# A change to a kernel

A Trainium2 kernel in raw Bass. Each change is traced through the code before it is run; then its result is given, and at the end why.

## The inputs

From the reference program:

~~~python
kernel_name = 'mk_hybrid_d1_jaxref_r8_a47c65'
~~~

The reference program's inputs, by name, type and shape:

~~~text
L0_attn_a_hidden_states: float32 [2, 512, 256]
L0_attn_a_w_qkv: float32 [768, 256]
L0_attn_a_b_qkv: float32 [768]
L0_attn_a_w_out: float32 [256, 256]
L0_attn_a_b_out: float32 [256]
L0_attn_b_q_kernel: float32 [16, 256, 128]
L0_attn_b_kv_kernel: float32 [2, 8, 256, 128]
L0_attn_b_out_kernel: float32 [16, 128, 256]
L0_attn_b_q_norm_scale: float32 [128]
L0_attn_b_k_norm_scale: float32 [128]
L0_ffn_wg_router: float32 [32, 256]
L0_ffn_w_gate: float32 [32, 256, 176]
L0_ffn_w_up: float32 [32, 256, 176]
L0_ffn_w_down: float32 [32, 176, 256]
L0_ffn_ws_gate: float32 [256, 352]
L0_ffn_ws_up: float32 [256, 352]
L0_ffn_ws_down: float32 [352, 256]
~~~

## The kernel

This version passes the check below. Parts that the changes do not touch are left out, as marked.

~~~python
from contextlib import ExitStack
import concourse.bass as bass
import numpy as np
from concourse import mybir
ALU = mybir.AluOpType
ACT = mybir.ActivationFunctionType
F32 = mybir.dt.float32
F32R = mybir.dt.float32r
BF16 = mybir.dt.bfloat16
I32 = mybir.dt.int32
U16 = mybir.dt.uint16
U32 = mybir.dt.uint32
X = mybir.AxisListType.X
P = 128
D = 256
DC = D // P
TOK = 1024
TILES = TOK // P
BATCHES = 2
BT = TILES // BATCHES
SEQ = BT * P
E = 32
TOP_K = 6
F_EXP = 176
F_SH = 352
CAP = 2 * (TOK * TOP_K // E)
SLOTS = E * CAP
# ... lines 28 to 31 left out
ROW = 320
ID = D + E
SPARE = ST * P
# ... lines 35 to 38 left out
GU = 2 * F_EXP
EW = DC * GU + 2 * D
# ... lines 41 to 49 stand in the diff
WINDOW = 128
assert WINDOW == P
QKV_B = (NQ + 2 * NKV) * HD
WB = QKV_B - 4 * HD
PIECE = 1024
PIECES = -(-WB // PIECE) + 1
CH = 4
K_CHUNKS = NKV // CH
# ... lines 58 to 61 left out
T_STEP = [3, 4, 4, 5, 6, 7]
SCALE_B = 0.08838834764831845
EPS_LN = 1e-5
EPS_RMS = 1e-6
MASKED = -1e30
OVER = 21504
# ... lines 68 to 73 stand in the diff
        self.engine, self.sem, self.base, self.n = engine, sem, base, 0
    def did(self, instruction):
        self.n += 1
        return instruction.then_inc(self.sem, 1)
    def wait(self):
        self.engine.wait_ge(self.sem, self.base + self.n)
def program(nc, x_in, w_qkv_a, b_qkv_a, w_out_a, b_out_a, w_qkv_b, w_out_b, q_scale, k_scale, w_router,
            w_shared, w_gate_up, w_down, identity_in, before_in, rope_in, mask_in, slot_rows, expert_out, out):
    with ExitStack() as ctx:
        token_rows = nc.dram_tensor("token_rows", (SLOTS, ROW), F32, kind="Internal").ap()
        sums_0 = [t[0:TOK + SPARE, :] for t in (slot_rows, expert_out)]
        sums_1 = [nc.dram_tensor(f"sums_{k}", (TOK + SPARE, D), F32, kind="Internal").ap()
                  for k in ("even", "odd")]
        def sb(name, shape, dt=F32):
            return ctx.enter_context(nc.sbuf_tensor(name, shape, dt))
        def sem(name):
            return ctx.enter_context(nc.semaphore(name))
        x_tok = sb("x_tok", [P, TILES, D])
        xn = sb("xn", [P, TILES, ROW])
# ... lines 93 to 96 left out
        raw = sb("raw", [P, 2, EW])
        identity = sb("identity", [P, P])
        before = sb("before", [P, 2, P], BF16)
        mask = sb("mask", [P, 2, HD])
        wr = sb("wr", [P, DC, E])
        route = sb("route", [P, 4, BT, E])
        b_qkv_sb = sb("b_qkv_sb", [P, 6])
        stats = sb("stats", [P, TILES, 6])
        mean_var = sb("mean_var", [P, TILES, 2])
        rstd = sb("rstd", [P, 3, NQ])
        row_rstd = sb("row_rstd", [P, 3, BT])
# ... lines 108 to 114 left out
        small = sb("small", [P, 3, TILES])
        turn = sb("turn", [P, 1])
        pool_turn = sb("pool_turn", [P, 1])
        top = sb("top", [P, TILES, 8])
# ... lines 119 to 127 left out
        w_raw_b, _ = part(0, DC * QKV_B)
        qT, at = part(0, 2, NQ, P)
        kT, at = part(at, 3, NKV, P)
        v_b, at = part(at, 3, NKV * HD)
        s_b, at = part(at, 2, 2, 2 * P)
        tables, at = part(at, 4, BT, HD)
        p_b, at = part(at, 2, 2, 2 * P)
        pT_b, at = part(at, 2, 2, 2 * P)
        encT, at = part(at, NQ, P)
        roped_01, at = part(at, 2, CH, HD)
        squares, at = part(at, 2, CH * HD)
        rope_a, at = part(at, 2, CH, HD)
        rope_b, at = part(at, 2, CH, HD)
# ... lines 141 to 143 left out
        rope_raw, at = part(8192, 2, BT, HD)
        scales_raw, at = part(at, 4, HD)
        w_raw_a, at = part(8192, DC, 3 * D)
        w_out_a_sb, at = part(at, DC, D)
        qkT, at = part(at, 2 * DC, SEQ)
        v_a, at = part(at, BT, D)
        p_a, at = part(at, 2, SEQ)
        pT_a, at = part(at, BT, SEQ)
        ctxT, at = part(at, DC, SEQ)
        b_out_sb, at = part(at, D)
        at = 11264
        gated, at = part(at, 2, SEQ)
        hid, at = part(at, 2, SEQ)
        yT, at = part(at, DC, TOK)
        odd_sums = yT.rearrange("p c n -> p (c n)").rearrange("p (i d) -> p i d", i=TILES)
        rows_in, at = part(at, 2, ST, ROW)
        rows_out, at = part(at, 2, ST, D)
        gate_sb, at = part(at, 2, F_EXP)
# ... lines 162 to 168 stand in the diff
        full_top = sb("full_top", [P, 8 * ROUNDS])
        full_ids = sb("full_ids", [P, 8 * ROUNDS], I32)
        full_count = sb("full_count", [P, 1], I32)
        top_ids = sb("top_ids", [P, TILES, 8], U32)
        slot_ids = sb("slot_ids", [P, TILES, TOP_K], U32)
# ... lines 174 to 179 left out
        bank = [ctx.enter_context(nc.psum_tensor(f"bank{k}", [P, 512], F32)) for k in range(8)]
        x_loaded = sem("x_loaded")
        made = sem("made")
# ... lines 183 to 188 left out
        sent = sem("sent")
        routed_exp = sem("routed_exp")
# ... lines 191 to 210 left out
        bb = phase("b", "step xn xnT xhi xlo whi wlo tab proj sq rotated sum rk rot krot t_mm t v"
                        " s_mm max exp p pt_mm pt e_mm e o_mm x")
        block = ctx.enter_context(nc.Block())
        def split(t, n):
            return t.rearrange("p (c n) -> p c n", c=n)
        def rsqrt_step(k, steps, value, eps, scale, n, work):
            v, y, t = (work[:, m, 0:n] for m in (2, 0, 1))
            steps.wait()
            if k == 0:
                op = nc.vector.tensor_scalar(v, value, scale, eps, ALU.mult, ALU.add)
            elif k == 1:
                op = nc.vector.tensor_scalar(t.bitcast(I32), v.bitcast(I32), 1, None,
                                             ALU.logical_shift_right)
            elif k == 2:
                op = nc.vector.tensor_scalar(y.bitcast(I32), t.bitcast(I32), -1.0, RSQRT_MAGIC,
                                             ALU.mult, ALU.add)
            elif k % 3 == 0:
                op = nc.vector.scalar_tensor_tensor(t, v, -0.5, y, ALU.mult, ALU.mult)
            elif k % 3 == 1:
                op = nc.vector.tensor_tensor(t, t, y, ALU.mult)
# ... lines 231 to 248 stand in the diff
            for _ in normalising(*what, **where):
# ... lines 250 to 257 stand in the diff
        def matmul3(out, hi, lo, rhs_hi, rhs_lo, start, stop):
            nc.tensor.matmul(out, hi, rhs_lo, start=start, stop=False)
# ... lines 260 to 272 left out
        (wf_hi, wf_lo), at = places(2, 0, SW)
        (h_hi, h_lo), at = places(2, at, SEQ)
        (we_hi, we_lo), at = places(2, at, EW)
        (xe_hi, xe_lo), at = places(2, at, DC, MAIN)
        (he_hi, he_lo), at = places(2, at, 2, P)
        assert at <= DC * WB
        def shared_loads(sp, s, first=0, end=SHT):
# ... lines 280 to 285 left out
        def expert_traffic(sp, layer, sums):
# ... lines 287 to 328 left out
            def third_tile(j, first=False):
                sp.wait_ge(s["ewlo"], E - 1 if first else j + E)
                e = sp.value_load(full_ids[0:1, bass.ds(j, 1)], min_val=0, max_val=E - 1)
                sp.dma_start(raw[:, 1, 0:DC * GU],
                             w_gate_up[bass.ds(e, 1)].rearrange("o p n -> p (o n)")).then_inc(s["more"], 16)
                sp.wait_ge(s["edlo"], E - 1 if first else j + E)
                sp.dma_start(raw[0:F_HALF, 1, DC * GU:EW],
                             w_down[bass.ds(e, 1)].rearrange("o p n -> p (o n)")).then_inc(s["more"], 16)
                sp.wait_ge(s["t_mm"], E - 1 if first else j + E)
# ... lines 338 to 344 stand in the diff
                third_tile(j + 1)
        def sums_back(sp, layer, sums):
            sp.wait_ge(all_added, layer + 1)
            for b in range(BATCHES):
                tiles = slice(BT * b, BT * (b + 1))
# ... lines 350 to 353 left out
        def _(sp):
            xv = x_in.rearrange("(b i p) d -> b p i d", b=BATCHES, p=P)
            sp.dma_start(x_tok[:, 0:BT, :], xv[0]).then_inc(x_loaded, 16)
# ... lines 357 to 394 left out
            sp.wait_ge(x_summed, BATCHES)
# ... lines 396 to 399 left out
            expert_traffic(sp, 1, sums_1)
            sums_back(sp, 1, sums_1)
            for b in range(BATCHES):
                sp.wait_ge(x_summed, BATCHES + b + 1)
# ... lines 404 to 422 stand in the diff
                for k in range(TILES):
                    last = nc.tensor.matmul(total, before[:, 1, :], picked[:, k, :], start=k == 0,
                                            stop=k == TILES - 1)
            last.then_inc(s["route_mm"], 1)
        counts = bank[6][:, 0:BT * E]
        fill = bank[6][:, BT * E:(BT + 1) * E]
        late_logits = bank[6][:, 2 * BT * E:3 * BT * E]
        def attention_a_pe(pe):
            pe.wait_ge(x_loaded, 32)
            for b in range(BATCHES):
                pe.wait_ge(a["xn"], BT * b + BT)
# ... lines 434 to 440 left out
                for m in range(2 * DC):
                    for c in range(DC):
                        last = matmul3(bank[2 + m][:, :], wa_hi[:, c, m * P:(m + 1) * P],
# ... lines 444 to 449 stand in the diff
                                       xT_hi[:, c, i * P:(i + 1) * P], xT_lo[:, c, i * P:(i + 1) * P],
                                       wa_hi[:, c, 2 * D:3 * D], wa_lo[:, c, 2 * D:3 * D],
# ... lines 452 to 460 left out
                def probs_transposed(q):
# ... lines 462 to 464 left out
                    for k in range(BT):
# ... lines 466 to 482 stand in the diff
                    for k in range(BT):
# ... lines 484 to 492 stand in the diff
                                                ctxT[:, c, i * P:(i + 1) * P], w_out_a_sb[:, c, :],
# ... lines 494 to 509 stand in the diff
                if h == 0:
# ... lines 511 to 515 left out
                if u >= 2:
                    pe.wait_ge(s["silu"], s.earlier["silu"] + u - 1)
# ... lines 518 to 522 left out
                if u >= 1:
                    pe.wait_ge(s["hid"], s.earlier["hid"] + u)
# ... lines 525 to 529 left out
            def down(j, h):
                u = 2 * j + h
                pe.wait_ge(s["hhi"], s.earlier["hhi"] + u + 1)
                pe.wait_ge(s["hlo"], s.earlier["hlo"] + u + 1)
                for m in range(DC):
                    w = slice(2 * D + m * P, 2 * D + (m + 1) * P)
                    last = matmul3(bank[2 * h + m][:, :], wf_hi[:, j % 2, w], wf_lo[:, j % 2, w],
# ... lines 537 to 543 stand in the diff
                down((u - 1) // 2, (u - 1) % 2)
# ... lines 545 to 661 left out
        def attention_b_pe(pe):
# ... lines 663 to 752 left out
            for t in range(TILES):
                more = t + 1 < TILES
                for g in range(NKV):
                    if g + 2 < NKV:
                        scores(t, g + 2)
                    if g == 0 and more and (t + 1) % BT == 0:
# ... lines 759 to 778 stand in the diff
                        project_out(t - 1, g)
                    if more and T_STEP.count(g) == 2:
                        transposed(t + 1, T_STEP.index(g) + 1)
                encode(t, NKV - 1)
                if more:
# ... lines 784 to 802 stand in the diff
            for b in range(BATCHES):
                for c in range(DC):
                    act.wait_ge(a["xnT"], DC * b + c + 1)
                    nc.scalar.activation(xT_hi[:, c, 0:SEQ], bank[c][:, :], ACT.Copy).then_inc(a["xhi"], 1)
                for m in range(2 * DC):
# ... lines 808 to 813 stand in the diff
                        act.wait_ge(a["pt_mm"], BT * b + q - 1)
                    nc.scalar.activation(p_a[:, q % 2, :], bank[SCORE_BANKS[q]][:, :], ACT.Exp, bias=nb[:, q, 0:1],
                                         scale=1.0 / 16.0, accum_out=lsum[:, q, 0:1]).then_inc(a["exp"], 1)
                def copy_probs(q):
                    act.wait_ge(a["pt_mm"], BT * b + q + 1)
                    nc.scalar.activation(pT_a[:, :, q * P:(q + 1) * P], split(bank[2 + q % 2][:, :], BT),
                                         ACT.Copy).then_inc(a["pt"], 1)
# ... lines 821 to 839 stand in the diff
                    nc.scalar.activation(xT_hi[:, c, hb * SEQ:(hb + 1) * SEQ], bank[2 * hb + c][:, :], ACT.Copy) \
                        .then_inc(s["xhi"], 1)
            def shared_weights(j):
                act.wait_ge((s["raw0"], s["raw1"])[j % 2], 16 * (j // 2) + 16)
                if j >= 2:
                    act.wait_ge(s["d_mm"], s.earlier["d_mm"] + 2 * (j - 1))
                nc.scalar.activation(wf_hi[:, j % 2, :], raw[:, j % 2, 0:SW], ACT.Copy).then_inc(s["whi"], 1)
# ... lines 847 to 855 stand in the diff
                if u >= 2:
                    act.wait_ge(s["hid"], s.earlier["hid"] + u - 1)
# ... lines 858 to 860 left out
                act.wait_ge(s["hid"], s.earlier["hid"] + u + 1)
                if u >= 2:
                    act.wait_ge(s["d_mm"], s.earlier["d_mm"] + u - 1)
                nc.scalar.activation(h_hi[:, h, :], hid[:, h, :], ACT.Copy).then_inc(s["hhi"], 1)
                if h == 0 and 1 <= j < SHT - 1:
                    shared_weights(j + 1)
            for h in range(2):
                act.wait_ge(s["d_mm"], s.earlier["d_mm"] + 2 * (SHT - 1) + h + 1)
# ... lines 869 to 978 left out
        def attention_b_act(act):
# ... lines 980 to 1043 left out
            for t in range(TILES):
                more = t + 1 < TILES
                for g in range(NKV):
# ... lines 1047 to 1049 left out
                        square(t + 1, g)
                    if g + 1 < NKV:
# ... lines 1052 to 1144 stand in the diff
        def attention_a_dve(dve, route_steps):
            dve.wait_ge(x_loaded, 32)
            steps = Steps(dve, a["step"])
            normalise(steps, 0, a["xn"])
            dve.wait_ge(a["whi"], 1)
            nc.vector.tensor_tensor(wa_lo, w_raw_a, wa_hi.bitcast(F32), ALU.subtract).then_inc(a["wlo"], 1)
            for b in range(BATCHES):
                for c in range(DC):
                    dve.wait_ge(a["xhi"], DC * b + c + 1)
                    nc.vector.tensor_tensor(xT_lo[:, c, 0:SEQ], bank[c][:, :], xT_hi[:, c, 0:SEQ].bitcast(F32),
                                            ALU.subtract).then_inc(a["xlo"], 1)
# ... lines 1156 to 1168 left out
                def probabilities(q):
                    dve.wait_ge(a["exp"], BT * b + q + 1)
                    steps.did(nc.vector.reciprocal(rl[:, q, 0:1], lsum[:, q, 0:1]))
# ... lines 1172 to 1187 stand in the diff
                    xt = x_tok[:, bass.ds(BT * b + 2 * k, 2), :]
                    nc.vector.tensor_tensor(xt, xt, split(bank[6 + k][:, :], 2), ALU.add).then_inc(a["x"], 1)
        def add_sums(dve, layer, b):
            dve.wait_ge(sums_loaded[b], 32 * (layer + 1))
            xt = x_tok[:, BT * b:BT * (b + 1), :]
            nc.vector.tensor_tensor(xt, xt, odd_sums[:, BT * b:BT * (b + 1), :], ALU.add).then_inc(x_summed, 1)
        def ffn_dve(dve, layer, steps, x_ready, x_count, between=None):
            s = f[layer]
            def split_tokens(hb):
                for c in range(DC):
                    dve.wait_ge(s["xhi"], DC * hb + c + 1)
                    tok = slice(hb * SEQ, (hb + 1) * SEQ)
                    nc.vector.tensor_tensor(xT_lo[:, c, tok], bank[2 * hb + c][:, :],
                                            xT_hi[:, c, tok].bitcast(F32), ALU.subtract).then_inc(s["xlo"], 1)
# ... lines 1202 to 1205 left out
            def find_full():
# ... lines 1207 to 1227 left out
                yield steps.did(nc.vector.tensor_scalar(full_ids[:, :], full_top[:, :], -1.0, float(E), ALU.mult,
                                                        ALU.add))
                yield steps.did(nc.vector.tensor_scalar(full_count[:, :], small[:, 0, 0:1], 1.0, None, ALU.max))
# ... lines 1231 to 1243 stand in the diff
                dve.wait_ge(s["u_mm"], s.earlier["u_mm"] + u + 1)
                dve.wait_ge(s["silu"], s.earlier["silu"] + u + 1)
                if u >= 2:
                    dve.wait_ge(s["hhi"], s.earlier["hhi"] + u - 1)
# ... lines 1248 to 1403 left out
        def attention_b_dve(dve, route_steps):
# ... lines 1405 to 1507 left out
            other = None
            for t in range(TILES):
                more = t + 1 < TILES
                norms = Norms(t + 1)
# ... lines 1512 to 1522 stand in the diff
                    probabilities(t, g, norms.step)
                    if g + 2 < NKV:
                        maximum(t, g + 2, norms.step)
                    if g == K_CHUNKS + 1:
                        norms.finish()
                    if more and g < KQ:
                        rotate(t + 1, g, norms.step)
                        sums(t + 1, g)
                        norms.start(g)
# ... lines 1532 to 1549 stand in the diff
        def _(dve):
            route_steps = [Steps(dve, f[k]["step"]) for k in range(2)]
            attention_a_dve(dve, route_steps[0])
# ... lines 1553 to 1557 left out
        def make_tables(pool):
            pool.wait_ge(rope_loaded, 16 * 7)
            pool.wait_ge(f[0]["hlo"], 2 * SHT)
            for k in range(4):
# ... lines 1562 to 1577 stand in the diff
                k, par = e // 2, e % 2
# ... lines 1579 to 1582 left out
                for m in range(ST):
                    nc.gpsimd.indirect_dma_start(
                        out=sums[par], out_offset=bass.IndirectOffsetOnAxis(ap=row_ids[:, e, m:m + 1], axis=0),
                        in_=rows_out[:, par, m, :], in_offset=None, bounds_check=TOK + SPARE - 1,
                        compute_op=ALU.add).then_inc(outs, 16)
# ... lines 1588 to 1594 stand in the diff
            with pool.Fori(0, count) as j:
# ... lines 1596 to 1602 left out
                nc.gpsimd.indirect_dma_start(
                    out=sums[0], out_offset=bass.IndirectOffsetOnAxis(ap=row_ids[:, E, 0:1], axis=0),
                    in_=rows_out[:, 0, 0, :], in_offset=None, bounds_check=TOK + SPARE - 1,
                    compute_op=ALU.add).then_inc(s["out0"], 16)
# ... lines 1607 to 1612 left out
        def _(pool):
# ... lines 1614 to 1633 left out
            for t in range(TILES):
                for c in range(KQ):
# ... lines 1636 to 1642 left out
                    nc.gpsimd.tensor_tensor(roped[PLACE[c]], by_twos(rope_a[:, c % 2]), by_twos(rope_b[:, c % 2]),
                                            ALU.add).then_inc(bb["rot"], 1)
                    if c == K_CHUNKS:
                        pool.wait_ge(bb["rk"], t + 1)
                        pool.wait_ge(bb["rot"], n)
                        for k in range(K_CHUNKS):
                            scale = rk[:, t % 2, k * CH:(k + 1) * CH].rearrange("p (i h) -> p i h", i=2)
# ... lines 1650 to 1656 stand in the diff
    before = np.stack([np.triu(np.full((P, P), one), 1), np.full((P, P), one)], 1)
    frac = np.arange(0, HD, 2, dtype=np.float32) / HD
    angle = np.arange(SEQ, dtype=np.float32)[:, None] / np.float32(10000.0) ** frac
# ... lines 1660 to 1686 left out
    identity, before, rope, mask = constants()
# ... lines 1688 to 1716 left out
~~~

## The check

Each version is built for the chip and then run in the instruction-level simulator with its race detector on. The run must end, and the outputs must be finite and agree with the reference within bounds. A version can fail by a data race, a semaphore race, a deadlock, NaN or inf, wrong values, a read of memory that it has not written, or a refusal by the build. The simulator fills memory that was never written with NaN and refuses most reads of bytes that still belong to an earlier tile.

## Change 1, to the kernel above

~~~diff
--- before.py
+++ after.py
@@ -41,9 +41,10 @@
 SHT = (F_SH + P - 1) // P
 SW = 3 * D
 LOGITS, PICKS, GATES, PLACES = range(1, 5)
-FULL = 1 + BATCHES * PLACES
+GROUPS = (((0, BT), (BT, BT)), ((0, BT), (BT, BT // 2), (BT + BT // 2, BT // 2)))
+FULL = [1 + len(groups) * PLACES for groups in GROUPS]
 NOWHERE = 1.0e6
-SCORE_BANKS = (0, 1, 4, 5)
+SCORE_BANKS = (4, 5, 0, 1)
 NQ = 16
 NKV = 8
 HD = 128
@@ -68,6 +69,7 @@
 STEPS_RSQRT = 12
 STEPS_LN = 2 * BT + STEPS_RSQRT
 STEPS_B = BATCHES * STEPS_LN + TILES * (2 * STEPS_RSQRT + 1) + 3 * NKV * TILES
+SCATTERED = 9
 RSQRT_MAGIC = float(0x5F3759DF)
 class Steps:
     def __init__(self, engine, sem, base=0):
@@ -162,7 +164,9 @@
         h_sb, at = part(at, 2, F_EXP)
         assert at <= OVER - ZERO
         zeros = over[:, OVER - ZERO:OVER]
-        router_rows = [raw[:, 0, 0:DC * SEQ].rearrange("p (c n) -> p c n", c=DC), yT[:, :, 0:SEQ]]
+        first_rows = raw[:, 0, 0:DC * SEQ].rearrange("p (c n) -> p c n", c=DC)
+        middle_rows = rope_a[:, 0].rearrange("p h d -> p (h d)").rearrange("p (c n) -> p c n", c=DC)
+        router_rows = [[first_rows, yT[:, :, 0:SEQ]], [first_rows, middle_rows, yT[:, :, 0:SEQ // 2]]]
         picked = sb("picked", [P, TILES, E], BF16)
         expert_ids = sb("expert_ids", [P, E])
         fuller = sb("fuller", [P, 2, E])
@@ -231,18 +235,20 @@
             else:
                 op = nc.vector.scalar_tensor_tensor(y, t, 1.5, y, ALU.add, ALU.mult)
             steps.did(op)
-        def normalising(steps, first, ready, place=BT):
-            tiles = [x_tok[:, bass.ds(first + i, 1), :].rearrange("p o d -> p (o d)") for i in range(BT)]
-            for i in range(BT):
+        def normalising(steps, first, ready, place=BT, n=BT, last_ready=None):
+            tiles = [x_tok[:, first + i, :] for i in range(n)]
+            for i in range(n):
+                if last_ready and i == n - 1:
+                    nc.vector.wait_ge(*last_ready)
                 yield steps.did(nc.vector.bn_stats(stats[:, i, :], tiles[i]))
             steps.wait()
             nc.vector.memset(turn[:, :], 0.0)
-            for i in range(BT):
+            for i in range(n):
                 yield steps.did(nc.vector.bn_aggr(mean_var[:, i, :], stats[:, i, :]))
             for k in range(STEPS_RSQRT):
-                yield rsqrt_step(k, steps, mean_var[:, 0:BT, 1], EPS_LN, 1.0, BT, row_rstd)
+                yield rsqrt_step(k, steps, mean_var[:, 0:n, 1], EPS_LN, 1.0, n, row_rstd)
             steps.wait()
-            for i in range(BT):
+            for i in range(n):
                 yield nc.vector.tensor_scalar(xn[:, place + i, 0:D], tiles[i], mean_var[:, i, 0:1],
                                               row_rstd[:, 0, i:i + 1], ALU.subtract, ALU.mult).then_inc(ready, 1)
         def normalise(*what, **where):
@@ -250,8 +256,8 @@
                 pass
         def xn_tile(i):
             return (i + BT) % TILES
-        def transpose_rows(into, place, c, done):
-            for i in range(BT):
+        def transpose_rows(into, place, c, done, n=BT):
+            for i in range(n):
                 last = nc.tensor.transpose(into[:, i * P:(i + 1) * P], xn[:, place + i, c * P:(c + 1) * P],
                                            identity[:, :])
             last.then_inc(done, 1)
@@ -338,7 +344,7 @@
                 sp.wait_ge(s["taken"], E - 1 if first else j + E)
                 sp.dma_start(rows_in[:, 0, 0, :], rows_of[bass.ds(e, 1), MAIN:CAP, :]
                              .rearrange("o p d -> p (o d)")).then_inc(s["more"], 16)
-            sp.wait_ge(s["routed"], FULL)
+            sp.wait_ge(s["routed"], FULL[layer])
             third_tile(0, first=True)
             count = sp.value_load(full_count[0:1, 0:1], min_val=1, max_val=MOST_FULL)
             with sp.Fori(0, count) as j:
@@ -404,19 +410,22 @@
                 sp.dma_start(out[b * SEQ:(b + 1) * SEQ, :].rearrange("(i p) d -> p i d", p=P),
                              x_tok[:, BT * b:BT * (b + 1), :]).then_inc(x_stored, 16)
             sp.wait_ge(x_stored, 16 * (2 + BATCHES))
-        def router_logits(pe, s, g, into):
+        def router_logits(pe, layer, g, into):
+            s, n = f[layer], GROUPS[layer][g][1]
             pe.wait_ge(const_loaded, 64)
             pe.wait_ge(s["rT"], DC * g + DC)
-            for i in range(BT):
-                for c in range(DC):
-                    last = nc.tensor.matmul(into[:, i * E:(i + 1) * E], router_rows[g][:, c, i * P:(i + 1) * P],
+            for i in range(n):
+                for c in range(DC):
+                    last = nc.tensor.matmul(into[:, i * E:(i + 1) * E],
+                                            router_rows[layer][g][:, c, i * P:(i + 1) * P],
                                             wr[:, c, :], start=c == 0, stop=c == DC - 1)
             last.then_inc(s["route_mm"], 1)
-        def count_earlier(pe, s, g, into, total=None):
+        def count_earlier(pe, layer, g, into, total=None):
+            s, (first, n) = f[layer], GROUPS[layer][g]
             pe.wait_ge(s["routed"], PICKS + PLACES * g)
-            for i in range(BT * g, BT * g + BT):
+            for i in range(first, first + n):
                 for k in range(i + 1):
-                    last = nc.tensor.matmul(into[:, (i - BT * g) * E:(i - BT * g + 1) * E],
+                    last = nc.tensor.matmul(into[:, (i - first) * E:(i - first + 1) * E],
                                             before[:, 0 if k == i else 1, :], picked[:, k, :],
                                             start=k == 0, stop=k == i)
             if total is not None:
@@ -444,6 +453,10 @@
                                        wa_lo[:, c, m * P:(m + 1) * P], xT_hi[:, c, 0:SEQ], xT_lo[:, c, 0:SEQ],
                                        c == 0, c == DC - 1)
                     last.then_inc(a["qk_mm"], 1)
+                if b:
+                    pe.wait_ge(f[0]["xn"], BT)
+                    for c in range(DC):
+                        transpose_rows(bank[c], BT, c, f[0]["rT_mm"])
                 for i in range(BT):
                     for c in range(DC):
                         last = matmul3(bank[6 + i // 2][:, (i % 2) * D:(i % 2 + 1) * D],
@@ -466,17 +479,17 @@
                         last = nc.tensor.transpose(bank[2 + q % 2][:, k * P:(k + 1) * P],
                                                    p_a[:, q % 2, k * P:(k + 1) * P], identity[:, :])
                     last.then_inc(a["pt_mm"], 1)
+                if b:
+                    router_logits(pe, 0, 0, bank[0])
                 for q in range(BT):
+                    if b and q == 2:
+                        pe.wait_ge(f[0]["routed"], LOGITS)
                     scores(q)
-                if b:
-                    pe.wait_ge(f[0]["xn"], BT)
-                    pe.wait_ge(a["v"], 2 * b + 2)
-                    for c in range(DC):
-                        transpose_rows(bank[6 + c], BT, c, f[0]["rT_mm"])
                 for q in range(BT):
                     probs_transposed(q)
                     if b and q == 1:
-                        router_logits(pe, f[0], 0, bank[6])
+                        pe.wait_ge(a["v"], 2 * b + 2)
+                        count_earlier(pe, 0, 0, bank[6])
                 pe.wait_ge(a["pt"], BT * b + BT)
                 pe.wait_ge(a["v"], 2 * b + 2)
                 for m in range(DC):
@@ -484,9 +497,9 @@
                         last = nc.tensor.matmul(bank[4 + m][:, :], v_a[:, k, m * P:(m + 1) * P], pT_a[:, k, :],
                                                 start=k == 0, stop=k == BT - 1)
                     last.then_inc(a["ctx_mm"], 1)
+                pe.wait_ge(a["ctx"], DC * b + DC)
                 if b:
-                    count_earlier(pe, f[0], 0, bank[0])
-                pe.wait_ge(a["ctx"], DC * b + DC)
+                    pe.wait_ge(f[0]["routed"], PLACES)
                 for i in range(BT):
                     for c in range(DC):
                         last = nc.tensor.matmul(bank[6 + i // 2][:, (i % 2) * D:(i % 2 + 1) * D],
@@ -494,16 +507,19 @@
                                                 start=c == 0, stop=c == DC - 1)
                     if i % 2:
                         last.then_inc(a["o_mm"], 1)
-        def ffn_pe(pe, s):
+        def ffn_pe(pe, layer):
+            s = f[layer]
+            late = len(GROUPS[layer]) - 1
+            late_first, late_n = GROUPS[layer][late]
             def shared_rows(hb):
                 for c in range(DC):
                     transpose_rows(bank[2 * hb + c], xn_tile(BT * hb), c, s["xnT"])
-            pe.wait_ge(s["routed"], PLACES)
+            pe.wait_ge(s["routed"], PLACES * late)
             shared_rows(0)
-            pe.wait_ge(s["xn"], 2 * BT)
+            pe.wait_ge(s["xn"], TILES)
             for c in range(DC):
-                transpose_rows(bank[2 + c], 0, c, s["rT_mm"])
-            router_logits(pe, s, 1, late_logits)
+                transpose_rows(bank[2 + c], xn_tile(late_first), c, s["rT_mm"], late_n)
+            router_logits(pe, layer, late, late_logits)
             def up(j, h):
                 u = 2 * j + h
                 tok = slice(h * SEQ, (h + 1) * SEQ)
@@ -537,7 +553,7 @@
                                    h_hi[:, h, :], h_lo[:, h, :], j == 0, j == SHT - 1)
                 last.then_inc(s["d_mm"], 1)
             up(0, 0)
-            count_earlier(pe, s, 1, counts, fill)
+            count_earlier(pe, layer, late, counts, fill)
             shared_rows(1)
             for u in range(1, 2 * SHT):
                 up(u // 2, u % 2)
@@ -759,20 +775,29 @@
                         batch_transposes((t + 1) // BT)
                     if more:
                         project(t + 1, g)
-                    if t == TILES - 2 and g < DC:
-                        pe.wait_ge(f[1]["xn"], BT)
-                        if g:
-                            pe.wait_ge(f[1]["rT"], g)
-                        transpose_rows(bank[2], BT, g, f[1]["rT_mm"])
-                    if t == TILES - 2 and g == DC:
-                        router_logits(pe, f[1], 0, bank[2])
+                    if t == BT + 1 and g == 2:
+                        pe.wait_ge(f[1]["rT"], 1)
+                        transpose_rows(bank[2], BT, 1, f[1]["rT_mm"])
                     if g:
                         encode(t, g - 1)
-                    if t == TILES - 1 and g == 1:
-                        count_earlier(pe, f[1], 0, bank[2])
+                    if t == BT + 1 and g == 1:
+                        pe.wait_ge(f[1]["xn"], BT)
+                        transpose_rows(bank[2], BT, 0, f[1]["rT_mm"])
+                    if t == BT + 2 and g == 0:
+                        count_earlier(pe, 1, 0, bank[2])
+                    if t == TILES - 1 and g == 2:
+                        pe.wait_ge(f[1]["xn"], BT + BT // 2)
+                        for c in range(DC):
+                            transpose_rows(bank[0][:, c * SEQ // 2:(c + 1) * SEQ // 2], 0, c, f[1]["rT_mm"], BT // 2)
+                    if t == TILES - 1 and g == 3:
+                        router_logits(pe, 1, 1, bank[1])
                     probs_transposed(t, g)
-                    if t == TILES - 2 and g == T_STEP[0]:
+                    if t == BT + 1 and g == 2:
+                        router_logits(pe, 1, 0, bank[2])
+                    if t == BT + 1 and g == T_STEP[0]:
                         pe.wait_ge(f[1]["routed"], LOGITS)
+                    if t == BT + 2 and g == T_STEP[0]:
+                        pe.wait_ge(f[1]["routed"], PLACES)
                     if more and g in T_STEP:
                         transposed(t + 1, T_STEP.index(g))
                     if t:
@@ -784,19 +809,23 @@
                     scores(t + 1, 0)
                     scores(t + 1, 1)
             for g in range(NKV):
+                if g == NKV // 2:
+                    count_earlier(pe, 1, 1, bank[1][:, SEQ // 2:])
                 project_out(TILES - 1, g)
         @block.tensor
         def _(pe):
             attention_a_pe(pe)
-            ffn_pe(pe, f[0])
+            ffn_pe(pe, 0)
             attention_b_pe(pe)
-            ffn_pe(pe, f[1])
-        def copy_router_rows(act, s, g, c, source):
+            ffn_pe(pe, 1)
+        def copy_router_rows(act, layer, g, c, source):
+            s, n = f[layer], GROUPS[layer][g][1] * P
             act.wait_ge(s["rT_mm"], DC * g + c + 1)
-            nc.scalar.activation(router_rows[g][:, c, :], source[:, :], ACT.Copy).then_inc(s["rT"], 1)
-        def router_exponentials(act, s, g):
-            act.wait_ge(s["routed"], LOGITS + PLACES * g)
-            nc.scalar.activation(route[:, 0], route[:, 0], ACT.Exp).then_inc(routed_exp, 1)
+            nc.scalar.activation(router_rows[layer][g][:, c, :], source[:, 0:n], ACT.Copy).then_inc(s["rT"], 1)
+        def router_exponentials(act, layer, g):
+            n = GROUPS[layer][g][1]
+            act.wait_ge(f[layer]["routed"], LOGITS + PLACES * g)
+            nc.scalar.activation(route[:, 0, 0:n], route[:, 0, 0:n], ACT.Exp).then_inc(routed_exp, 1)
         def attention_a_act(act):
             act.wait_ge(wa_loaded, 32)
             nc.scalar.activation(wa_hi, w_raw_a, ACT.Copy).then_inc(a["whi"], 1)
@@ -808,6 +837,11 @@
                     act.wait_ge(a["qk_mm"], 2 * DC * b + m + 1)
                     nc.scalar.activation(qkT[:, m, :], bank[2 + m][:, :], ACT.Identity,
                                          bias=b_qkv_sb[:, m:m + 1]).then_inc(a["qk"], 1)
+                if b:
+                    act.wait_ge(made, 4)
+                    for c in range(DC):
+                        copy_router_rows(act, 0, 0, c, bank[c])
+                    router_exponentials(act, 0, 0)
                 def exponentials(q):
                     act.wait_ge(a["max"], BT * b + q + 1)
                     if q >= 2:
@@ -821,19 +855,15 @@
                 exponentials(0)
                 for q in range(1, BT):
                     exponentials(q)
-                    if b and q == 1:
-                        act.wait_ge(made, 4)
-                        for c in range(DC):
-                            copy_router_rows(act, f[0], 0, c, bank[6 + c])
                     copy_probs(q - 1)
                 copy_probs(BT - 1)
-                if b:
-                    router_exponentials(act, f[0], 0)
                 for m in range(DC):
                     act.wait_ge(a["ctx_mm"], DC * b + m + 1)
                     nc.scalar.activation(ctxT[:, m, :], bank[4 + m][:, :], ACT.Identity,
                                          bias=b_qkv_sb[:, 2 * DC + m:2 * DC + m + 1]).then_inc(a["ctx"], 1)
-        def ffn_act(act, s):
+        def ffn_act(act, layer):
+            s = f[layer]
+            late = len(GROUPS[layer]) - 1
             def split_tokens(hb):
                 for c in range(DC):
                     act.wait_ge(s["xnT"], DC * hb + c + 1)
@@ -847,9 +877,9 @@
             split_tokens(0)
             shared_weights(0)
             for c in range(DC):
-                copy_router_rows(act, s, 1, c, bank[2 + c])
+                copy_router_rows(act, layer, late, c, bank[2 + c])
             shared_weights(1)
-            router_exponentials(act, s, 1)
+            router_exponentials(act, layer, late)
             for u in range(2 * SHT):
                 j, h = u // 2, u % 2
                 act.wait_ge(s["g_mm"], s.earlier["g_mm"] + u + 1)
@@ -1052,93 +1082,104 @@
                         exponentials(t, g + 1)
                     if g:
                         copy_encoded(t, g - 1)
+                    if t == BT + 1 and g in (1, 2):
+                        copy_router_rows(act, 1, 0, g - 1, bank[2])
+                    if t == BT + 1 and g == 3:
+                        router_exponentials(act, 1, 0)
+                    if t == TILES - 1 and g == 2:
+                        act.wait_ge(f[1]["rT_mm"], 2 * DC)
+                        for c in range(DC):
+                            copy_router_rows(act, 1, 1, c, bank[0][:, c * SEQ // 2:])
+                    if t == TILES - 1 and g == 4:
+                        router_exponentials(act, 1, 1)
                     copy_probs(t, g)
                     if more and g in T_STEP:
                         copy_transposed(t + 1, T_STEP.index(g))
                     if more and T_STEP.count(g) == 2:
                         copy_transposed(t + 1, T_STEP.index(g) + 1)
-                    if t == TILES - 2 and g < DC:
-                        copy_router_rows(act, f[1], 0, g, bank[2])
-                    if t == TILES - 2 and g == DC + 1:
-                        router_exponentials(act, f[1], 0)
                 copy_encoded(t, NKV - 1)
                 if more:
                     exponentials(t + 1, 0)
         @block.scalar
         def _(act):
             attention_a_act(act)
-            ffn_act(act, f[0])
+            ffn_act(act, 0)
             attention_b_act(act)
-            ffn_act(act, f[1])
+            ffn_act(act, 1)
         def spread(t, n):
             return t.unsqueeze(2).to_broadcast([P, t.shape[1], n])
         def routing(dve, layer, steps, g, logits, before_me):
             s = f[layer]
-            of = slice(BT * g, BT * g + BT)
-            tiles = range(BT * g, BT * g + BT)
-            logits = split(logits, BT)
-            before_me = split(before_me, BT)
-            place = xn_tile(BT * g)
+            first, n = GROUPS[layer][g]
+            of = slice(first, first + n)
+            tiles = range(first, first + n)
+            logits = split(logits[:, 0:n * E], n)
+            before_me = split(before_me[:, 0:n * E], n)
+            place = xn_tile(first)
+            earlier = layer * len(GROUPS[0])
+            choice = [route[:, k, 0:n] for k in range(4)]
             dve.wait_ge(s["route_mm"], 2 * g + 1)
             yield steps.did(nc.vector.reduce_max(small[:, 0, of], logits, axis=X))
             steps.wait()
-            yield nc.vector.tensor_tensor(route[:, 0], logits, spread(small[:, 0, of], E), ALU.subtract) \
+            yield nc.vector.tensor_tensor(choice[0], logits, spread(small[:, 0, of], E), ALU.subtract) \
                 .then_inc(s["routed"], 1)
-            dve.wait_ge(routed_exp, BATCHES * layer + g + 1)
-            yield steps.did(nc.vector.reduce_sum(small[:, 1, of], route[:, 0], axis=X))
+            dve.wait_ge(routed_exp, earlier + g + 1)
+            yield steps.did(nc.vector.reduce_sum(small[:, 1, of], choice[0], axis=X))
             steps.wait()
             yield steps.did(nc.vector.reciprocal(small[:, 2, of], small[:, 1, of]))
             steps.wait()
-            yield steps.did(nc.vector.tensor_tensor(route[:, 0], route[:, 0], spread(small[:, 2, of], E), ALU.mult))
+            yield steps.did(nc.vector.tensor_tensor(choice[0], choice[0], spread(small[:, 2, of], E), ALU.mult))
             steps.wait()
             for i in tiles:
-                yield steps.did(nc.vector.max(top[:, i, :], route[:, 0, i - BT * g, :]))
+                yield steps.did(nc.vector.max(top[:, i, :], choice[0][:, i - first, :]))
             steps.wait()
             dve.wait_ge(made, 1)
-            every = expert_ids[:, :].unsqueeze(1).to_broadcast([P, BT, E])
-            least = top[:, of, TOP_K - 1:TOP_K].to_broadcast([P, BT, E])
+            every = expert_ids[:, :].unsqueeze(1).to_broadcast([P, n, E])
+            least = top[:, of, TOP_K - 1:TOP_K].to_broadcast([P, n, E])
             for i in tiles:
-                yield steps.did(nc.vector.max_index(top_ids[:, i, :], top[:, i, :], route[:, 0, i - BT * g, :]))
-            yield steps.did(nc.vector.tensor_tensor(route[:, 1], route[:, 0], least, ALU.is_gt))
-            yield steps.did(nc.vector.tensor_tensor(route[:, 2], route[:, 0], least, ALU.is_equal))
+                yield steps.did(nc.vector.max_index(top_ids[:, i, :], top[:, i, :], choice[0][:, i - first, :]))
+            yield steps.did(nc.vector.tensor_tensor(choice[1], choice[0], least, ALU.is_gt))
+            yield steps.did(nc.vector.tensor_tensor(choice[2], choice[0], least, ALU.is_equal))
             steps.wait()
             yield steps.did(nc.vector.tensor_tensor(
-                route[:, 3], every, top_ids[:, of, TOP_K - 1:TOP_K].to_broadcast([P, BT, E]), ALU.is_le))
+                choice[3], every, top_ids[:, of, TOP_K - 1:TOP_K].to_broadcast([P, n, E]), ALU.is_le))
             steps.wait()
-            yield steps.did(nc.vector.tensor_tensor(route[:, 2], route[:, 2], route[:, 3], ALU.mult))
+            yield steps.did(nc.vector.tensor_tensor(choice[2], choice[2], choice[3], ALU.mult))
             steps.wait()
-            yield nc.vector.tensor_tensor(picked[:, of, :], route[:, 2], route[:, 1], ALU.add) \
+            yield nc.vector.tensor_tensor(picked[:, of, :], choice[2], choice[1], ALU.add) \
                 .then_inc(s["routed"], 1)
-            yield steps.did(nc.vector.tensor_tensor(route[:, 2], route[:, 2], route[:, 1], ALU.add))
+            yield steps.did(nc.vector.tensor_tensor(choice[2], choice[2], choice[1], ALU.add))
             yield steps.did(nc.vector.reduce_sum(small[:, 0, of], top[:, of, 0:TOP_K], axis=X))
             steps.wait()
             yield steps.did(nc.vector.tensor_scalar(small[:, 1, of], small[:, 0, of], 1e-20, None, ALU.add))
-            yield steps.did(nc.vector.scalar_tensor_tensor(route[:, 1], every, float(CAP), route[:, 2],
+            yield steps.did(nc.vector.scalar_tensor_tensor(choice[1], every, float(CAP), choice[2],
                                                            ALU.mult, ALU.mult))
             steps.wait()
             yield steps.did(nc.vector.reciprocal(small[:, 2, of], small[:, 1, of]))
-            yield steps.did(nc.vector.tensor_tensor(route[:, 1], route[:, 1], route[:, 2], ALU.add))
+            yield steps.did(nc.vector.tensor_tensor(choice[1], choice[1], choice[2], ALU.add))
             steps.wait()
-            yield nc.vector.tensor_tensor(xn[:, place:place + BT, D:ID], route[:, 0], spread(small[:, 2, of], E),
+            yield nc.vector.tensor_tensor(xn[:, place:place + n, D:ID], choice[0], spread(small[:, 2, of], E),
                                           ALU.mult).then_inc(s["routed"], 1)
             dve.wait_ge(s["route_mm"], 2 * g + 2)
-            yield steps.did(nc.vector.scalar_tensor_tensor(route[:, 2], before_me, float(CAP), route[:, 2],
+            yield steps.did(nc.vector.scalar_tensor_tensor(choice[2], before_me, float(CAP), choice[2],
                                                            ALU.is_lt, ALU.mult))
-            yield steps.did(nc.vector.tensor_tensor(route[:, 3], before_me, route[:, 1], ALU.add))
+            yield steps.did(nc.vector.tensor_tensor(choice[3], before_me, choice[1], ALU.add))
             steps.wait()
-            yield steps.did(nc.vector.tensor_tensor(route[:, 3], route[:, 3], route[:, 2], ALU.mult))
+            yield steps.did(nc.vector.tensor_tensor(choice[3], choice[3], choice[2], ALU.mult))
             steps.wait()
             for i in tiles:
-                yield steps.did(nc.vector.max(top[:, i, :], route[:, 3, i - BT * g, :]))
+                yield steps.did(nc.vector.max(top[:, i, :], choice[3][:, i - first, :]))
             steps.wait()
             slots = top[:, of, 0:TOP_K]
-            nowhere = route[:, 1].rearrange("p i e -> p (i e)")[:, 0:BT * TOP_K] \
-                .rearrange("p (i k) -> p i k", i=BT)
+            nowhere = route[:, 1].rearrange("p i e -> p (i e)")[:, 0:n * TOP_K] \
+                .rearrange("p (i k) -> p i k", i=n)
             yield steps.did(nc.vector.tensor_scalar(nowhere, slots, 0.5, NOWHERE, ALU.is_lt, ALU.mult))
             steps.wait()
             yield nc.vector.scalar_tensor_tensor(slot_ids[:, of, :], slots, -1.0, nowhere, ALU.add, ALU.add) \
                 .then_inc(s["routed"], 1)
-        UNTIL_LOGITS, UNTIL_GATES = 2, 2 + 3 + 2 * BT + 12
+        UNTIL_LOGITS = 2
+        def until_gates(n):
+            return UNTIL_LOGITS + 3 + 2 * n + 12
         def advance(work, n):
             for _ in range(n):
                 next(work, None)
@@ -1172,16 +1213,18 @@
                     steps.wait()
                     nc.vector.tensor_scalar(p_a[:, q % 2, :], p_a[:, q % 2, :], rl[:, q, 0:1], None, ALU.mult) \
                         .then_inc(a["p"], 1)
+                work = routing(dve, 0, route_steps, 0, bank[0], bank[6]) if b else iter(())
+                advance(work, UNTIL_LOGITS)
                 maximum(0)
+                advance(work, 6)
                 for q in range(1, BT):
                     maximum(q)
+                    advance(work, 6 if q == 1 else 0)
                     probabilities(q - 1)
+                    advance(work, (6, 5, 9)[q - 1])
                 probabilities(BT - 1)
                 if b == 0:
                     normalise(steps, BT, a["xn"], place=0)
-                else:
-                    for _ in routing(dve, 0, route_steps, 0, bank[6][:, 0:BT * E], bank[0][:, 0:BT * E]):
-                        pass
                 dve.wait_ge(a["bias"], b + 1)
                 for k in range(2):
                     dve.wait_ge(a["o_mm"], 2 * b + k + 1)
@@ -1231,13 +1274,15 @@
                 steps.wait()
                 yield nc.vector.memset(turn[:, :], 0.0).then_inc(s["routed"], 1)
             dve.wait_ge(x_ready, x_count)
-            normalise(steps, BT, s["xn"], place=0)
+            late = len(GROUPS[layer]) - 1
+            late_first, late_n = GROUPS[layer][late]
+            normalise(steps, late_first, s["xn"], place=xn_tile(late_first), n=late_n)
             split_tokens(0)
             shared_weights(0)
-            second = routing(dve, layer, steps, 1, late_logits, counts)
+            second = routing(dve, layer, steps, late, late_logits, counts)
             advance(second, UNTIL_LOGITS)
             shared_weights(1)
-            advance(second, UNTIL_GATES - UNTIL_LOGITS)
+            advance(second, until_gates(late_n) - UNTIL_LOGITS)
             full = find_full()
             def hidden_products(u):
                 h = u % 2
@@ -1512,11 +1557,15 @@
                 if t == 1:
                     dve.wait_ge(x_summed, BATCHES)
                     other = normalising(steps, BT, bb["xn"])
+                if t == BT:
+                    dve.wait_ge(bb["x"], BT - 1)
+                    other = normalising(route_steps, 0, f[1]["xn"], last_ready=(bb["x"], BT))
                 if t == BT + 1:
-                    dve.wait_ge(bb["x"], BT)
-                    other = normalising(route_steps, 0, f[1]["xn"])
-                if t == TILES - 2:
-                    other = routing(dve, 1, route_steps, 0, bank[2][:, 0:BT * E], bank[2][:, 0:BT * E])
+                    routed = routing(dve, 1, route_steps, 0, bank[2], bank[2])
+                if t == TILES - 1:
+                    dve.wait_ge(bb["x"], TILES - 2)
+                    other = normalising(route_steps, BT, f[1]["xn"], place=0, n=BT // 2)
+                    routed = routing(dve, 1, route_steps, 1, bank[1], bank[1][:, SEQ // 2:])
                 for g in range(NKV):
                     if g == 0 and more and (t + 1) % BT == 0:
                         rest_of_rows((t + 1) // BT)
@@ -1532,18 +1581,26 @@
                     elif more:
                         for _ in range(3):
                             norms.step()
-                    if t in (1, BT + 1):
+                    if t == 1:
                         advance(other, 4)
-                    if t == TILES - 2:
-                        advance(other, UNTIL_LOGITS if g == DC else 4 if g > DC + 1 else 0)
+                    if t == BT:
+                        advance(other, 1 if g >= NKV - BT + 1 else 0)
+                    if t == BT + 1:
+                        if g == 0:
+                            advance(other, 100)
+                        advance(routed, (0, 0, UNTIL_LOGITS, 5, 5, 5, 5, 3)[g])
+                    if t == BT + 2:
+                        advance(routed, (5, 4)[g] if g < 2 else 0)
                     if t == TILES - 1:
-                        advance(other, UNTIL_GATES - UNTIL_LOGITS - 16 if g == 0 else 5 if g > 1 else 0)
+                        advance(other, 9 if g < 2 else 0)
+                        advance(routed, (0, 0, 0, UNTIL_LOGITS, 5, 5, 5, 4)[g])
                 norms.finish()
                 if more:
                     maximum(t + 1, 0, norms.step)
                     maximum(t + 1, 1, norms.step)
                 if t:
                     residual(t - 1)
+            advance(routed, 100)
             residual(TILES - 1)
             assert steps.n == STEPS_B, steps.n
         @block.vector
@@ -1562,16 +1619,19 @@
                 nc.gpsimd.tensor_tensor(tables[:, k], rope_raw[:, k % 2],
                                         scales_raw[:, k, :].unsqueeze(1).to_broadcast([P, BT, HD]), ALU.mult) \
                     .then_inc(bb["tab"], 1)
-        def ffn_pool(pool, layer, sums, between=None):
+        def scatter_rows(pool, layer, first, end):
+            for j in range(first, end):
+                i, k = j // TOP_K, j % TOP_K
+                for g, (tile, _) in enumerate(GROUPS[layer]):
+                    if i == tile and (k == 0 or j == first):
+                        pool.wait_ge(f[layer]["routed"], PLACES * (g + 1))
+                nc.gpsimd.indirect_dma_start(
+                    out=token_rows, out_offset=bass.IndirectOffsetOnAxis(ap=slot_ids[:, i, k:k + 1], axis=0),
+                    in_=xn[:, xn_tile(i), :], in_offset=None, bounds_check=SLOTS - 1, oob_is_err=False) \
+                    .then_inc(sent, 16)
+        def ffn_pool(pool, layer, sums, between=None, scattered=0):
             s = f[layer]
-            for i in range(TILES):
-                if i % BT == 0:
-                    pool.wait_ge(s["routed"], PLACES * (i // BT + 1))
-                for k in range(TOP_K):
-                    nc.gpsimd.indirect_dma_start(
-                        out=token_rows, out_offset=bass.IndirectOffsetOnAxis(ap=slot_ids[:, i, k:k + 1], axis=0),
-                        in_=xn[:, xn_tile(i), :], in_offset=None, bounds_check=SLOTS - 1, oob_is_err=False) \
-                        .then_inc(sent, 16)
+            scatter_rows(pool, layer, scattered, TILES * TOP_K)
             if between:
                 between(pool)
             def add_rows(e):
@@ -1588,7 +1648,7 @@
             pool.wait_ge(x_stored, 16 * (layer + 1))
             for e in range(2, E):
                 add_rows(e - 2)
-            pool.wait_ge(s["routed"], FULL)
+            pool.wait_ge(s["routed"], FULL[layer])
             for e in range(E - 2, E):
                 add_rows(e)
             count = pool.value_load(full_count[0:1, 0:1], min_val=1, max_val=MOST_FULL)
@@ -1650,7 +1710,10 @@
                             nc.gpsimd.tensor_tensor(roped[k], roped[k],
                                                     scale.unsqueeze(3).to_broadcast([P, 2, CH // 2, HD]),
                                                     ALU.mult).then_inc(bb["krot"], 1)
-            ffn_pool(pool, 1, sums_1)
+                    if t == TILES - 1 and c > K_CHUNKS:
+                        at = (c - K_CHUNKS - 1) * SCATTERED // 3
+                        scatter_rows(pool, 1, at, at + SCATTERED // 3)
+            ffn_pool(pool, 1, sums_1, scattered=SCATTERED)
 def constants():
     one = np.uint16(0x3F80)
     identity = np.eye(P, dtype=np.float32)
~~~

### Trace

1. The hunks, in order.
 - Constants: `GROUPS`, `FULL` as a list, `SCORE_BANKS` now (4,5,0,1), `SCATTERED`.
 - `router_rows` becomes per layer and group; new `middle_rows` in `rope_a[:, 0]`.
 - `normalising` gains `n` and `last_ready`; `transpose_rows` gains `n`.
 - SP and Pool wait for `FULL[layer]`.
 - `router_logits`, `count_earlier`, `copy_router_rows`, `router_exponentials` and `routing` take layer and group.
 - Attention A, PE/ACT/DVE: routing of group 0 moves earlier; banks 0, 1, 6; waits on `routed`, `rT`, `xn`.
 - `ffn_*`: the last group is `late`.
 - Attention B, PE/ACT/DVE: layer 1's group 0 at t=5 and 6 in bank 2, group 1 at t=7 in banks 0 and 1.
 - Pool: nine scatters issued during tile 7.

2. Counts. Each routing group makes four `routed` increments (logits, picks, gates, places), and `find_full` one. Layer 0: 1+2·4=9. Layer 1: 1+3·4=13. `routed_exp`: layer 0 makes 2, so layer 1 waits 3, 4, 5, matching three ACT increments. `rT` and `rT_mm` for layer 1 go 2, 4, 6, and `copy_router_rows` asks for `DC*g+c+1`, at most 6. `xn` in layer 1: 4+2+2=8=`TILES`. All agree.

3. Yields. Routing up to gates is 2+3+2n+12: 25 for n=4, 21 for n=2. The rest is n+5: 9 for n=4. Attention A: 2+6+6+6+5+9=34, complete. Layer 1 at t=5: 2+5+5+5+5+3=25, then t=6: 5+4=9, complete. At t=7: 2+5+5+5+4=21, and `advance(routed, 100)` ends it. `normalising` with n=2: 2+2+12+2=18=9+9. The t=4 normaliser takes three `bn_stats` at g=5,6,7; the fourth waits `x`≥4 at t=5 g=0, met by `residual(3)` at the end of t=4.

4. Attention A banks, b=1. Do the new transposes into banks 0 and 1 overwrite the x^T that ACT and DVE still read? The QK products issued just before consume `xT_hi` and `xT_lo`, which come from those reads; the waits are in left-out lines, but their operands need them. `router_logits` into bank 0 waits `rT`≥2, after ACT copied both banks. `scores(2)` goes to bank 0 and follows `pe.wait_ge(f[0]["routed"], LOGITS)`, after DVE's max and subtract. `scores(0)` and `scores(1)` in banks 4 and 5 read `qkT`, which ACT copies out of banks 2 to 5; the wait is in left-out lines, but these operands need those copies. The ctx products at the end reuse 4 and 5 after `pt`≥BT·b+BT, hence after every exponential. Closed.

5. Can attention A lock? PE now waits `f[0]["xn"]`≥4 before the v products. If DVE copied v before normalising, both would stop. The DVE order is in left-out lines 1156 to 1168, so nothing is asserted from them; no printed line makes the cycle. The rest: DVE's first two yields need `route_mm` 1; PE issues that before `scores(0)`; ACT copies the rows before its first exponential. `router_exponentials` needs `routed` 1, just given. DVE's nine yields at q=3 need `route_mm` 2, issued after `probs_transposed(1)`, which needs only `probabilities(1)`, done at q=2. No cycle among these.

6. Bank 6 in attention A. Counts go there after `a["v"]`≥2b+2, so v has been evacuated. The output projection into bank 6 follows `wait_ge(f[0]["routed"], PLACES)`, after DVE's two reads of the counts. Closed by that line.

7. Attention B, t=5, bank 2. PE g=1: waits `xn`≥4 (DVE finishes it at g=0), transposes c=0. ACT g=1 copies it. PE g=2: waits `rT`≥1, transposes c=1, then `encode(5,1)`, `probs_transposed(5,2)`, and logits, which wait `rT`≥2. Does ACT reach that copy? At g=2 it first does `exponentials(5,3)` and `copy_encoded(5,1)`; the encode is issued before PE blocks. DVE g=2 waits `route_mm` 1 after `probabilities(5,2)`, which PE needs. PE at g=3 waits `routed` 1 before the query transposes take bank 2. ACT's exponentials at g=3 come after `copy_encoded(5,2)`, whose encode PE issues before the wait. No cycle.

8. t=6. Counts enter bank 2 at g=0, with `routed`≥2 already met. DVE reads them at g=0 and ends at g=1; PE waits `PLACES` at g=3 before reusing the bank. Is the last ACT read of bank 2 from t=5 ordered before the counts? That wait would be in the left-out bodies of `scores` or `transposed`; the earlier version also wrote bank 2 at t=6 g=0, which is no proof. Printed lines show no breach.

9. t=7. PE g=2 waits `xn`≥6 (DVE's 18th yield at g=1), writes columns 0:256 and 256:512 of bank 0. The Trainium skill says TensorE writing a bank quadrant while another engine reads it is a collision even at other columns. ACT's `act.wait_ge(f[1]["rT_mm"], 2 * DC)` holds both copies until both transposes end. Slices: `bank[0][:, c*256:]` then `[:, 0:256]`, matching `middle_rows` at [P,2,256]. No projection runs at t=7; who last read banks 0 and 1 is left out, but tile 7's scores and encode consume what those banks held.

10. `middle_rows`, is it still in use? `rope_a` is written by DVE `rotate` and read by Pool for tile 7's chunks, during t=6. PE's transposes of the rotated rows and ACT's copies of them precede scores of t=7, so ACT's write at t=7 g=2 comes afterwards. Offsets: qT 4096, kT 7168, v 10240, s_b 11264, tables 13312, p_b 14336, pT_b 15360, encT 17408, roped 18432, squares 19456, so `rope_a[:, 0]` is 19456 to 19968. Buffers of the later feed-forward phase may lie there, but PE reads it at g=3, before that phase.

11. Bank 1. Logits occupy columns 0:64 and counts 256:320. `count_earlier` waits `PICKS+PLACES`=6, past the logits read, so DVE is not reading while PE writes. A `start` clears bits over the bank, which the Trainium skill says leaves data alone, and the logits group is finished. DVE: `residual(6)`, then the remaining yields wait `route_mm` 4, issued after `project_out(7,3)`, which needs nothing later than `residual(6)`. In `ffn_pe`, `routed`≥8 precedes new writes to banks 0 and 1.

12. Pool. At tile 7, c=3,4,5, scatters j=0..8. The j=0 trip waits `routed`≥4, reached by DVE at t=6 g=1, before chunk 3 is rotated at g=3. `ffn_pool` resumes at j=9; j=24 (i=4) waits 8 and j=36 (i=6) waits 12. Sources `xn[4]`, `xn[5]` are not rewritten: group 1 uses places 0,1 and the late group 2,3. Any clearing of `token_rows` for layer 1 is in left-out SP lines; no wait for it stood between the loop and the old first scatter, so any wait would already precede the loop's end.

13. The late group in layer 1: `xn_tile(6)`=2 for transposes, normalising and gates alike; logits use bank 6 columns 256:320, counts 0:64, `fill` 128:160. Consistent.

14. Weighing: no printed line gives a fault. The riskiest new access is the split use of bank 0 at t=7, closed by ACT's wait for `2 * DC`. The leftover risk is the unseen DVE order around `f[0]["xn"]` (a hang), and unseen readers of banks 0 to 2 (a race). The forecast is a pass.

Verdict before the run: it passes the check (chance of passing: 80 in 100).

### Result

The version passed the check. It also gave the right result on a Trainium2 chip.

## Why change 1 passed

A near version failed with a data race:

~~~text
PsumBankConflict: PSUM bank conflict (core 0): Activation READ(bank0) and the earlier PE WRITE(bank0) both use PSUM bank 0, partitions 0-31, and nothing orders them: the earlier instruction is PE instruction #2684 and engine Activation is only synchronized with PE instructions through #2682.
Prior Instruction I-3165 :  PE Matmult out=[dt.float32@bank0_set+384:[[512, 128], [1, 128]]] in=[dt.float32@identity_set:[[128, 128], [1, 128]], dt.float32@xn_set+448:[[2560, 128], [1, 128]]] start_tensor_calc=True stop_tensor_calc=True is_transpose=True tile_size=(128, 128) tile_position=(0, 0)  update:S[f1_rT_mm]++1
[cut]
~~~

From that version to this one:

~~~diff
--- before.py
+++ after.py
@@ -1088,4 +1088,5 @@
                         router_exponentials(act, 1, 0)
                     if t == TILES - 1 and g == 2:
+                        act.wait_ge(f[1]["rT_mm"], 2 * DC)
                         for c in range(DC):
                             copy_router_rows(act, 1, 1, c, bank[0][:, c * SEQ // 2:])
~~~

At tile 7, `g == 2`, the PE puts both transposed halves of the second router group into one bank: `transpose_rows(bank[0][:, c * SEQ // 2:(c + 1) * SEQ // 2], 0, c, f[1]["rT_mm"], BT // 2)`. The ACT engine copies both halves out of it. `copy_router_rows` waits only for its own half, `DC * g + c + 1`, which is 3 for c=0 and 4 for c=1, so alone it lets the c=0 copy read bank 0 while the c=1 transposes write columns 256:512. The line `act.wait_ge(f[1]["rT_mm"], 2 * DC)` asks for 4 first, after both halves.

The near version lacks that line. Its message gives an ACT read of bank 0 against PE instruction #2684, an identity transpose at `bank0_set+384` that increments `f1_rT_mm`: the second tile of c=1. ACT was synchronized only through #2682, likely the end of c=0. The message does not print the ACT instruction; likely it is the c=0 copy.

The message states the rule for bank 0, partitions 0-31: two engines must not use one bank and quadrant unordered. The Trainium skill's PSUM page adds that this holds at disjoint columns too. Elsewhere the halves are kept apart otherwise: attention A uses `bank[c]`, and at t=5 the PE waits `rT` before the second half reuses bank 2.

The trace in hindsight. The forecast was right. Step 9 decided it: it named the shared bank, cited the collision at other columns and closed it with `2 * DC`, the line the near version lacks. One clause of step 9 is too broad: "No projection runs at t=7" holds for `project`, which is under `if more`, but `project_out(t - 1, g)` still runs there under `if t:`; the verdict does not rest on it. Rechecked: routing takes 34 yields for n=4; the layer totals are 9 and 13; the second group's two halves fill columns 0:256 and 256:512 of bank 0.

Steps 4, 5, 8, 9 and 12 rested partly on left-out lines: the order of DVE's v copies around `f[0]["xn"]`, the last readers of banks 0 to 2, and the clearing of `token_rows`. Step 10 took DVE's writes of `rope_a`, and the uses of the rotated rows by PE and ACT, from unprinted bodies; only Pool's read of `rope_a` is printed. The pass shows no hang and no conflict reported there; the chip run only shows a right result.

To carry over. When two transposed halves are packed into one PSUM bank and another engine copies each out, check that the first copy waits for the last write to that bank, not just for its own half's columns, or that the write of the second half waits for the first copy.
